# A change to a kernel

A Trainium2 kernel in Tile for eight cores. Each change is traced through the code before it is run; then its result is given, and at the end why.

## The inputs

From the reference program:

~~~python
kernel_name = 'mk_early_fusion_d1_tok_img1024_r4_2694e1'
~~~

The reference program's inputs, by name, type and shape, before any split over the cores:

~~~text
x: bfloat16 [8, 128, 128, 3]
txt: bfloat16 [8, 128, 256]
L0_tok_W: bfloat16 [768, 256]
L0_attn_Wq: bfloat16 [256, 256]
L0_attn_gq: bfloat16 [256]
L0_attn_bq: bfloat16 [256]
L0_attn_Wk: bfloat16 [256, 256]
L0_attn_gk: bfloat16 [256]
L0_attn_bk: bfloat16 [256]
L0_attn_Wv: bfloat16 [256, 256]
L0_attn_gv: bfloat16 [256]
L0_attn_bv: bfloat16 [256]
L0_attn_Wp: bfloat16 [256, 256]
L0_attn_bp: bfloat16 [256]
L0_ffn_W_fc: bfloat16 [1024, 256]
L0_ffn_ln_w: bfloat16 [1024]
L0_ffn_ln_b: bfloat16 [1024]
L0_ffn_W_proj: bfloat16 [256, 1024]
~~~

## The kernel

This version passes the check below.

~~~python
import contextlib
from concourse import mybir, masks
from concourse.replica_groups import (
    PhysicalAddress,
    get_dma_mask_from_physical,
    logical_to_physical_core_id,
)
BF = mybir.dt.bfloat16
F32 = mybir.dt.float32
ALU = mybir.AluOpType
ACT = mybir.ActivationFunctionType
AX = mybir.AxisListType
ET = mybir.EngineType
B = ("core_a", "core_b", "hbm")
NH = 1024
P = 96
def input_shard_spec():
    return {
        "x": (B, None, None, None),
        "txt": (B, None, None),
        "L0_ffn_W_fc": (B, None),
        "L0_ffn_W_proj": (None, B),
        "L0_ffn_ln_w": (B,),
        "L0_ffn_ln_b": (B,),
    }
def rank_address(arm, r):
    phys = logical_to_physical_core_id(arm.logical - arm.logical % 8 + r, arm.node_id_4)
    return PhysicalAddress.from_phys(phys, node_id=arm.node_id_4)
def kernel(tc, ins, outs):
    nc = tc.nc
    out = outs[0]
    V, S, G, T, SP = nc.vector, nc.scalar, nc.gpsimd, nc.tensor, nc.sync
    with contextlib.ExitStack() as es:
        sb = es.enter_context(tc.sbuf_pool(name="sb", bufs=1))
        tp = es.enter_context(tc.psum_pool(name="tp", bufs=2))
        mm = es.enter_context(tc.psum_pool(name="mm", bufs=2))
        big = es.enter_context(tc.psum_pool(name="big", bufs=3))
        st = es.enter_context(tc.psum_pool(name="st", bufs=1))
        es.enter_context(tc.manual_schedule(engines={ET.PE, ET.Activation, ET.DVE, ET.Pool, ET.SP}))
        x_sb = sb.tile([128, 512], BF, name="x_sb")
        wt = sb.tile([112, 8, 256], BF, name="wt")
        hA = sb.tile([P, 256], BF, name="hA")
        hB = sb.tile([P, 256], BF, name="hB")
        wn = sb.tile([128, 4, 2, 256], BF, name="wn")
        wfc = sb.tile([128, 256], BF, name="wfc")
        wpj = sb.tile([128, 2, 128], BF, name="wpj")
        vl = sb.tile([32, 128], BF, name="vl")
        vb = sb.tile([32, 128], BF, name="vb")
        bp = sb.tile([P, 256], BF, name="bp")
        junk = sb.tile([128, 256], BF, name="junk")
        eps = sb.tile([128, 1], F32, name="eps")
        V.memset(junk[:], 0.0)
        V.memset(eps[:], 1e-5)
        scr = sb.tile([128, 1], F32, name="scr")
        S.activation(scr[:], eps[:], ACT.Abs_reciprocal_sqrt)
        V.memset(x_sb[:, 0:64], 0.0)
        V.memset(x_sb[:, 448:512], 0.0)
        V.memset(wt[0:16], 0.0)
        V.memset(vl[:], 0.0)
        V.memset(vb[:], 0.0)
        SP.dma_start(out=x_sb[:, 64:448], in_=ins["x"][0].rearrange("p w c -> p (w c)"))
        SP.dma_start(out=wt[16:112], in_=ins["L0_tok_W"].rearrange("(g p) h -> p g h", g=8))
        SP.dma_start(out=hB[:], in_=ins["txt"][0, 32:128])
        SP.dma_start(out=hA[64:96], in_=ins["txt"][0, 0:32])
        SP.dma_start(out=wfc[:], in_=ins["L0_ffn_W_fc"][:, :])
        SP.dma_start(out=wpj[:], in_=ins["L0_ffn_W_proj"].rearrange("(k p) h -> p k h", p=128))
        for i, n in enumerate("qkv"):
            SP.dma_start(out=wn[:, i], in_=ins["L0_attn_W" + n].rearrange("(k p) d -> p k d", p=128))
        SP.dma_start(out=wn[:, 3], in_=ins["L0_attn_Wp"].rearrange("(k p) d -> p k d", p=128))
        SP.dma_start(out=bp[:], in_=ins["L0_attn_bp"].rearrange("(o d) -> o d", o=1).broadcast_to([P, 256]))
        for i, n in enumerate(("ffn_ln_w", "ffn_ln_b")):
            SP.dma_start(out=vl[i:i + 1], in_=ins["L0_" + n].rearrange("(k p) -> k p", p=128))
        for i, n in enumerate(("gq", "gk", "gv", "bq", "bk", "bv")):
            SP.dma_start(out=vb[2 * i:2 * i + 2], in_=ins["L0_attn_" + n].rearrange("(k p) -> k p", p=128))
        ident = sb.tile([128, 128], BF, name="ident")
        masks.make_identity(nc, ident[:])
        stt = st.tile([128, 512], F32, name="st")
        def warm(n):
            for _ in range(n):
                T.matmul(stt[:, 256:512], junk[:, 0:128], junk[:], start=True, stop=True)
        perm = sb.tile([128, 2, 8, 8], BF, name="perm")
        V.tensor_copy(perm[:], ident[:].rearrange("p (i g t) -> p t g i", g=8, t=2))
        xT = sb.tile([128, 9 * 64], BF, name="xT")
        V.memset(xT[:, 512:576], 0.0)
        ones_f = sb.tile([128, 128], F32, name="ones_f")
        V.memset(ones_f[:], 1.0)
        ones_b = sb.tile([128, 1], BF, name="ones_b")
        V.memset(ones_b[:], 1.0)
        flo = sb.tile([128, 1], F32, name="flo")
        V.memset(flo[:], 0.5e-6 / 8)
        mhalf = sb.tile([128, 6], F32, name="mhalf")
        V.memset(mhalf[:], -0.5)
        gs = sb.tile([128, 8, 2], F32, name="gs")
        bsv = sb.tile([128, 8, 6], F32, name="bsv")
        bs = sb.tile([128, 8, 8], F32, name="bs")
        wg = sb.tile([128, 8, 518], BF, name="wg")
        fg = [sb.tile([P, 7, 256], BF, name="fg%d" % c) for c in range(2)]
        cc_es = contextlib.ExitStack()
        cc = cc_es.enter_context(tc.collective(
            replica_groups=[list(range(8))],
            shared_outs=[gs[:], bsv[:], bs[:], wg[:], fg[0][:], fg[1][:]], sems=7))
        g = sb.tile([128, 8, 2, P + 1], BF, name="g")
        G.memset(g[:, :, :, P:P + 1], 1.0)
        qT = sb.tile([128, 518], BF, name="qT")
        G.memset(qT[:, 512:518], 1.0)
        bmask = sb.tile([128, 2, 128], BF, name="bmask")
        G.memset(bmask[:], 0.25)
        bm3 = bmask[:].rearrange("p a (j e) -> p a j e", e=16)
        G.affine_select(out=bm3, in_=bm3, pattern=[[0, 2], [-16, 8], [0, 16]], compare_op=ALU.is_ge, fill=0.0,
                        base=0, channel_multiplier=1)
        G.affine_select(out=bm3, in_=bm3, pattern=[[0, 2], [16, 8], [0, 16]], compare_op=ALU.is_ge, fill=0.0,
                        base=15, channel_multiplier=-1)
        xnT = sb.tile([128, 2, 2 * P], BF, name="xnT")
        s6 = sb.tile([P, 4, 6], F32, name="s6")
        mv = sb.tile([P, 4, 2], F32, name="mv")
        rs = sb.tile([P, 4], F32, name="rs")
        xn = sb.tile([P, 4, 256], BF, name="xn")
        def ln_rstd(i):
            S.activation(rs[:, i:i + 1], mv[:, i, 1:2], ACT.Abs_reciprocal_sqrt, bias=eps[:P])
        def ln_apply(src, i):
            V.tensor_scalar(xn[:, i], src, mv[:, i, 0:1], rs[:, i:i + 1], op0=ALU.subtract, op1=ALU.mult)
        def ln_T(p, i):
            for k in range(2):
                T.transpose(p[:, k], xn[:, i, k * 128:(k + 1) * 128], ident[:P, :P])
        warm(9)
        for t in range(2):
            p = tp.tile([128, 8, 64], F32, name="tp")
            pv = p[:].rearrange("c g (i j) -> c g i j", j=8)
            for j in range(8):
                c0 = 64 + 48 * j - (16, 64)[t]
                T.matmul(pv[:, :, :, j], x_sb[:, c0:c0 + 128], perm[:, t], start=True, stop=True)
            sl = slice(64 * t, 64 * t + 64)
            for h in range(2):
                (V.tensor_copy if t == 0 else S.copy)(
                    xT[sl, 256 * h:256 * h + 256], p[sl, 4 * h:4 * h + 4].rearrange("c g k -> c (g k)"))
        warm(3)
        hp = mm.tile([P, 256], F32, name="mm")
        for gi in range(8):
            T.matmul(hp[:], xT[0:112, gi * 64:gi * 64 + P], wt[:, gi], start=(gi == 0), stop=(gi == 7))
        V.bn_stats(s6[:, 1], hB[:])
        V.bn_aggr(mv[:, 1], s6[:, 1])
        ln_rstd(1)
        ln_apply(hB[:], 1)
        V.bn_stats(s6[64:96, 0], hA[64:96])
        pB = mm.tile([128, 2, P], BF, name="mm")
        ln_T(pB, 1)
        gl = sb.tile([128, 2], F32, name="gl")
        ab = sb.tile([128, 256], BF, name="ab")
        S.activation(ab[:], wfc[:], ACT.Abs, accum_out=gl[:, 0:1])
        S.activation(ab[:], wpj[:].rearrange("p k h -> p (k h)"), ACT.Abs, accum_out=gl[:, 1:2])
        cc.remote_dma_broadcast_einops(gs[:], gl[:], remote_sem=cc.sems[0], repeat="R p f -> S p R f")
        cc.wait_inc(cc.sems[0], 16, acquire=[gs[:]])
        wT = sb.tile([128, 4, 2, 256], BF, name="wT")
        def w_T(w, pool, name, copy):
            p = pool.tile([128, 2, 256], BF, name=name)
            for k in range(2):
                for eb in range(2):
                    T.transpose(p[:, k, eb * 128:(eb + 1) * 128],
                                wn[:, w, eb, k * 128:(k + 1) * 128], ident[:])
            return lambda: copy(wT[:, w], p[:])
        ev_q = w_T(0, tp, "tp", S.copy)
        ev_k = w_T(1, tp, "tp", S.copy)
        ev_v = w_T(2, big, "big", V.tensor_copy)
        qkv = [None] * 3
        for w in (2, 0, 1):
            qkv[w] = big.tile([128, 2, 2 * P], F32, name="big")
        bst = sb.tile([128, 4, 6], F32, name="bst")
        bl = sb.tile([128, 8], F32, name="bl")
        blv = sb.tile([128, 6], F32, name="blv")
        V.memset(blv[:], 0.0)
        def qkv_mm(w, eb, c):
            for k in range(2):
                T.matmul(qkv[w][:, eb, c * P:(c + 1) * P], wT[:, w, k, eb * 128:(eb + 1) * 128],
                         xnT[:, k, c * P:(c + 1) * P], start=(k == 0), stop=(k == 1))
        V.bn_stats(s6[0:64, 0], hp[0:64])
        V.bn_aggr(mv[:, 0], s6[:, 0])
        S.copy(hA[0:64], hp[0:64])
        ln_rstd(0)
        ev_q()
        V.tensor_copy(xnT[:, :, P:2 * P], pB[:])
        ln_apply(hA[:], 0)
        ev_v()
        pA = mm.tile([128, 2, P], BF, name="mm")
        T.matmul(stt[:, 0:16], ones_f[:], gs[:].rearrange("p r f -> p (r f)"), start=True, stop=True)
        ln_T(pA, 0)
        ev_p = w_T(3, tp, "tp", S.copy)
        V.tensor_copy(xnT[:, :, 0:P], pA[:])
        th = sb.tile([128, 2, 8], F32, name="th")
        tpos = sb.tile([128, 2], F32, name="tpos")
        for i in range(2):
            S.activation(th[:, i], stt[:, 0:16].rearrange("p (r f) -> p f r", f=2)[:, i], ACT.Identity,
                         scale=0.5 / (256 * NH), bias=flo[:], accum_out=tpos[:, i:i + 1])
        ev_k()
        ev_p()
        for w, c in ((2, 1), (0, 1), (2, 0), (0, 0), (1, 1), (1, 0)):
            for eb in range(2):
                qkv_mm(w, eb, c)
        qn = sb.tile([128, 2, 256], BF, name="qn")
        qb = sb.tile([128, 2, 256], BF, name="qb")
        ws = (wfc[:], wpj[:].rearrange("p k h -> p (k h)"))
        qa = sb.tile([128, 256], BF, name="qa")
        def q_lo(i):
            V.tensor_scalar(qb[:, i], ws[i], -1.0, tpos[:, i:i + 1], op0=ALU.mult, op1=ALU.is_gt)
        q_lo(0)
        V.tensor_scalar(qa[:], ws[0], tpos[:, 0:1], None, op0=ALU.is_gt)
        q_lo(1)
        G.tensor_sub(qn[:, 0], qa[:], qb[:, 0])
        sq = sb.tile([128, 4, 2 * P], BF, name="sq")
        e2 = sb.tile([128, 2], F32, name="e2")
        bl3 = bl[:].rearrange("p (j t) -> p j t", t=2)
        for eb in range(2):
            S.activation(sq[:, 2 * eb], qkv[1][:, eb], ACT.Identity, scale=1.0 / 192, accum_out=bl3[:, 2 + eb, 0:1])
            S.activation(sq[:, 2 * eb + 1], qkv[1][:, eb], ACT.Square, scale=192.0 ** -0.5,
                         accum_out=bl3[:, 2 + eb, 1:2])
        for eb in range(2):
            V.bn_stats(bst[:, eb], qkv[2][:, eb])
        for eb in range(2):
            V.bn_aggr(blv[:, 3 * eb:3 * eb + 2], bst[:, eb])
        cc.remote_dma_broadcast_einops(bsv[:], blv[:], remote_sem=cc.sems[6], repeat="R p f -> S p R f")
        cc.wait_inc(cc.sems[6], 16, acquire=[bsv[:]])
        for eb in range(2):
            V.bn_stats(bst[:, 2 + eb], qkv[0][:, eb])
        for eb in range(2):
            V.bn_aggr(bl3[:, eb], bst[:, 2 + eb])
        V.tensor_mul(e2[:], bl3[:, 0:2, 0], bl3[:, 0:2, 0])
        V.tensor_add(bl3[:, 0:2, 1], bl3[:, 0:2, 1], e2[:])
        cc.remote_dma_broadcast_einops(bs[:], bl[:], remote_sem=cc.sems[1], repeat="R p f -> S p R f")
        cc.wait_inc(cc.sems[1], 16, acquire=[bs[:]])
        qp = [tp.tile([128, 2, 128], BF, name="tp")]
        def q_T(i):
            for k in range(2):
                T.transpose(qp[i][:, k], qn[:, i, k * 128:(k + 1) * 128], ident[:])
        q_T(0)
        S.copy(qT[:, 0:256], qp[0][:].rearrange("p a b -> p (a b)"))
        py = []
        def residual(h):
            py.append(mm.tile([P, 256], F32, name="mm"))
            T.matmul(py[-1][:], ident[:P, :P], h[:], start=True, stop=False)
            T.matmul(py[-1][:], ident[:P, :P], bp[:], start=False, stop=False)
        residual(hA)
        vp = mm.tile([128, 2, 32], BF, name="mm")
        for i, t in enumerate((vl, vb)):
            T.transpose(vp[:, i], t[:], ident[:32, :32])
        lnv = sb.tile([128, 1], F32, name="lnv")
        lnvb = sb.tile([128, 2], BF, name="lnvb")
        gm = sb.tile([128, 2, 6], F32, name="gm")
        b4 = sb.tile([128, 6], F32, name="b4")
        S.activation(b4[:], vp[:, 1, 6:12], ACT.Copy, scale=4.0, bias=-4.0)
        S.mul(gm[:, 0], vp[:, 1, 0:6], 4.0 * 8 ** 0.5)
        S.mul(lnv[:], vp[:, 0, 0:1], NH ** 0.5)
        S.mul(lnvb[:, 0:1], vp[:, 0, 0:1], NH ** 0.5)
        S.copy(lnvb[:, 1:2], vp[:, 0, 1:2])
        S.activation(scr[:], eps[:], ACT.Sigmoid)
        qp.append(tp.tile([128, 2, 128], BF, name="tp"))
        bsum = sb.tile([128, 2, 6], F32, name="bsum")
        bv = sb.tile([128, 6], F32, name="bv")
        br = sb.tile([128, 6], F32, name="br")
        sc = sb.tile([128, 2, 6], F32, name="sc")
        bi = sb.tile([128, 6], F32, name="bi")
        v_, qk_ = slice(4, 6), slice(0, 4)
        def var(js, step):
            if step == 0:
                V.scalar_tensor_tensor(bv[:, js], bsum[:, 0, js], 1.0 / 8, bsum[:, 0, js], op0=ALU.mult, op1=ALU.mult)
            elif step == 1:
                V.tensor_sub(bv[:, js], bsum[:, 1, js], bv[:, js])
            else:
                V.tensor_scalar(bv[:, js], bv[:, js], 0.0, 8e-5, op0=ALU.max, op1=ALU.add)
        def bpow(js):
            G.tensor_tensor(br[:, js], bv[:, js], mhalf[:, 0:2], op=ALU.pow)
        def gmean(js):
            V.scalar_tensor_tensor(gm[:, 1, js], bsum[:, 0, js], 1.0 / 8, gm[:, 0, js], op0=ALU.mult, op1=ALU.mult)
        def coef_s(js, n=2):
            V.tensor_mul(sc[:, :, js], gm[:, :, js], br[:, js].unsqueeze(1).broadcast_to([128, 2, n]))
        def coef_b(js):
            V.tensor_sub(bi[:, js], b4[:, js], sc[:, 1, js])
        qpT = sb.tile([128, 256], BF, name="qpT")
        pub = stt[:, 80:84]
        qps = qp[1][:].rearrange("p a b -> p (a b)")
        bv3 = bsv[:].rearrange("p r (e t) -> p r e t", t=3)
        V.tensor_mul(bv3[:, :, :, 2], bv3[:, :, :, 0], bv3[:, :, :, 0])
        V.tensor_reduce(bsum[:, 0, v_], bv3[:, :, :, 0].rearrange("p r e -> p e r"), axis=AX.X, op=ALU.add)
        V.tensor_reduce(bsum[:, 1, v_], bv3[:, :, :, 1:3].rearrange("p r e t -> p e r t"), axis=AX.XY, op=ALU.add)
        for step in range(3):
            var(v_, step)
        bpow(v_)
        V.scalar_tensor_tensor(qn[:, 1], ws[1], tpos[:, 1:2], qb[:, 1], op0=ALU.is_gt, op1=ALU.subtract)
        warm(8)
        q_T(1)
        residual(hB)
        V.tensor_reduce(bsum[:, :, qk_], bs[:].rearrange("p r (j t) -> p t j r", t=2), axis=AX.X, op=ALU.add)
        var(qk_, 0)
        gmean(v_)
        var(qk_, 1)
        coef_s(v_)
        var(qk_, 2)
        for eb in range(2):
            bpow(slice(eb, 4, 2))
        coef_b(v_)
        V.tensor_copy(qpT[:], qps)
        V.tensor_scalar(qT[:, 256:512], qps, lnv[:], None, op0=ALU.mult)
        gmean(qk_)
        for k in range(2):
            T.matmul(pub[:, 2 * k:2 * k + 2], qpT[:, k * 128:(k + 1) * 128], lnvb[:], start=True, stop=True)
        V.tensor_copy(qT[:, 513:517], pub[:])
        cc.remote_dma_broadcast_einops(wg[:], qT[:], remote_sem=cc.sems[2], repeat="R p f -> S p R f")
        cc.wait_inc(cc.sems[2], 16, acquire=[wg[:]])
        coef_s(slice(0, 4, 2))
        coef_b(slice(0, 4, 2))
        vT = sb.tile([128, 2, 2 * P], BF, name="vT")
        qs = sb.tile([128, 2, 2 * P], BF, name="qs")
        ks = sb.tile([128, 2, 2 * P], BF, name="ks")
        vs = sb.tile([P, 2, 2, 128], BF, name="vs")
        vv = sb.tile([128, 2, 128], BF, name="vv")
        M = sb.tile([128, 2, 256], BF, name="M")
        qk = sb.tile([128, 2, 2 * P], BF, name="qk")
        def sig(d, w, eb):
            j = 2 * w + eb
            S.activation(d[:, eb], qkv[w][:, eb], ACT.Sigmoid, bias=bi[:, j:j + 1], scale=sc[:, 0, j:j + 1])
        pt = [tp.tile([P, 2, 128], BF, name="tp") for _ in range(2)]
        pm = []
        for eb in range(2):
            sig(vT, 2, eb)
            for c in range(2):
                T.transpose(pt[eb][:, c], vT[:, eb, c * P:(c + 1) * P], ident[:])
            V.tensor_copy(vs[:, eb], pt[eb][:])
            if eb == 0:
                coef_s(slice(1, 4, 2))
            else:
                coef_b(slice(1, 4, 2))
        for eb in range(2):
            sig(qs, 0, eb)
            sig(ks, 1, eb)
        pvv = (stt[:, 0:128], big.tile([128, 128], F32, name="big")[:])
        for eb in range(2):
            for c in range(2):
                T.matmul(pvv[eb], vs[:, eb, c], vs[:, eb, c], start=(c == 0), stop=(c == 1))
            V.tensor_mul(vv[:, eb], pvv[eb], bmask[:, eb])
        V.tensor_mul(qk[:, 0], qs[:, 0], ks[:, 0])
        for eb in range(2):
            pm.append(tp.tile([128, 256], F32, name="tp"))
            T.matmul(pm[eb][:], vv[:, eb], wT[:, 3, eb], start=True, stop=True)
        V.tensor_copy(M[:, 0], pm[0][:])
        V.tensor_mul(qk[:, 1], qs[:, 1], ks[:, 1])
        S.copy(M[:, 1], pm[1][:])
        for c in range(2):
            for eb in range(2):
                T.matmul(py[c][:], qk[:, eb, c * P:(c + 1) * P], M[:, eb], start=False, stop=(eb == 1))
        x2T = sb.tile([128, 2, 2 * P], BF, name="x2T")
        ubf = sb.tile([128, 4], F32, name="ubf")
        ubc = sb.tile([128, 4], BF, name="ubc")
        V.bn_stats(s6[:, 2], py[0][:])
        V.bn_aggr(mv[:, 2], s6[:, 2])
        ln_rstd(2)
        V.bn_stats(s6[:, 3], py[1][:])
        V.bn_aggr(mv[:, 3], s6[:, 3])
        ln_rstd(3)
        S.activation(scr[:], eps[:], ACT.Gelu)
        warm(7)
        ln_apply(py[0][:], 2)
        V.tensor_reduce(ubf[:], wg[:, :, 513:517].rearrange("p r f -> p f r"), axis=AX.X, op=ALU.add)
        G.tensor_copy(ubc[:], ubf[:])
        seen = sb.tile([128, 4], F32, name="seen")
        for i, t in enumerate((gs, bsv, bs, wg)):
            G.tensor_copy(seen[:, i:i + 1], t[:, 0, 0:1])
        p2 = [tp.tile([128, 2, P], BF, name="tp") for _ in range(2)]
        ln_T(p2[0], 2)
        def half(k):
            ks_ = slice(128 * k, 128 * k + 128)
            V.tensor_scalar(xn[:, 3, ks_], py[1][:, ks_], mv[:, 3, 0:1], rs[:, 3:4], op0=ALU.subtract, op1=ALU.mult)
        half(0)
        V.tensor_copy(x2T[:, :, 0:P], p2[0][:])
        half(1)
        junk2 = sb.tile([P, P], BF, name="junk2")
        s2 = sb.tile([P, 2], F32, name="s2")
        pg = []
        pu = stt[:].rearrange("p (f a b) -> p f a b", f=2, b=128)
        def rows():
            for f in range(2):
                for k in range(2):
                    T.matmul(pu[:, f, k], ubc[:, 2 * k + f:2 * k + f + 1].broadcast_to([128, 128]), ident[:],
                             start=True, stop=True)
        def ffn1(c, j4):
            cs = slice(c * P, (c + 1) * P)
            if True:
                pf = big.tile([128, 4, P], F32, name="big")
                for i in range(4):
                    for k in range(2):
                        T.matmul(pf[:, i], wg[:, 4 * j4 + i, k * 128:(k + 1) * 128], x2T[:, k, cs],
                                 start=(k == 0), stop=(k == 1))
                js = slice(4 * j4, 4 * j4 + 4)
                S.activation(g[:, js, c, 0:P], pf[:], ACT.Gelu)
        ss = []
        def ffn_stats(c):
            ss.append(big.tile([P, P + 1], F32, name="big"))
            for j in range(8):
                T.matmul(ss[c][:], g[:, j, c, 0:P], g[:, j, c], start=(j == 0), stop=(j == 7))
        def ffn2(c, js, h=None):
            hs = slice(None) if h is None else slice(128 * h, 128 * h + 128)
            if js[0] == 0:
                pg.append(mm.tile([P, 256], F32, name="mm") if h else tp.tile([P, 256], F32, name="tp"))
            for j in js:
                T.matmul(pg[-1][:, hs], g[:, j, c, 0:P], wg[:, j, 256:512][:, hs], start=(j == 0),
                         stop=(c == 1 and j == 7))
        mu = sb.tile([P, 2, 256], BF, name="mu")
        mg = sb.tile([P, 2], F32, name="mg")
        vg = sb.tile([P, 2], F32, name="vg")
        rg = sb.tile([P, 2], F32, name="rg")
        f2 = [sb.tile([P, 256], BF, name="f2%d" % c) for c in range(2)]
        def ffn_var(c):
            c1 = slice(c, c + 1)
            s1 = ss[c][:, P:P + 1]
            V.tensor_scalar(mg[:, c1], s1, -1.0 / NH, None, op0=ALU.mult)
            V.scalar_tensor_tensor(junk2[:], ss[c][:, 0:P], NH * 1e-5, ident[:P, :P], op0=ALU.add, op1=ALU.mult,
                                   accum_out=s2[:, c1])
            V.tensor_scalar(vg[:, c1], s1, mg[:, c1], None, op0=ALU.mult)
            V.tensor_scalar(vg[:, c1], s2[:, c1], vg[:, c1], NH * 1e-5, op0=ALU.add, op1=ALU.max)
            G.tensor_tensor(rg[:, c1], vg[:, c1], mhalf[:P, c1], op=ALU.pow)
        def ffn_mean(c):
            S.activation(mu[:, c], ub[:P, 0:256], ACT.Copy, scale=mg[:, c:c + 1])
        def ffn_center(c, hs=slice(None)):
            T.matmul(pg[-1][:, hs], ident[:P, :P], mu[:, c, hs], start=False, stop=(c == 0))
        def ffn_out(c, p, hs=slice(None)):
            V.scalar_tensor_tensor(f2[c][:, hs], p[:, hs], rg[:, c:c + 1], hb[:, c, hs], op0=ALU.mult, op1=ALU.add)
        def send(c):
            o = out[:, c * P:(c + 1) * P, :].rearrange("r p f -> p r f")
            for arm in tc.SwitchCoreId([ET.Pool, ET.SP], n=128):
                me = arm.logical % 8
                to = rank_address(arm, 0)
                if me:
                    mask = get_dma_mask_from_physical(arm.pa.phys, to.phys)
                    cc.remote_dma(fg[c][:, me - 1], f2[c][:], remote_sem=cc.sems[3 + c], pid=to.pnc,
                                  routing_id=to.rid, dma_engine_mask=mask,
                                  local_sem=None if c else cc.sems[5])
                    if c:
                        cc.wait_inc(cc.sems[5], bin(mask).count("1"), acquire_for_writing=[f2[0][:]],
                                    block_collective=True)
                else:
                    n = sum(bin(get_dma_mask_from_physical(rank_address(arm, r).phys, to.phys)).count("1")
                            for r in range(1, 8))
                    SP.dma_start(out=o[:, 0], in_=f2[c][:])
                    cc.wait_inc(cc.sems[3 + c], n, acquire=[fg[c][:]])
                    SP.dma_start(out=o[:, 1:8], in_=fg[c][:])
        ub = sb.tile([128, 512], BF, name="ub")
        hb = sb.tile([P, 2, 256], F32, name="hb")
        rows()
        ffn1(0, 0)
        ln_T(p2[1], 3)
        V.tensor_copy(x2T[:, :, P:2 * P], p2[1][:])
        V.tensor_copy(ub[:], stt[:])
        for c in range(2):
            V.tensor_add(hb[:, c], py[c][:], ub[:P, 256:512])
        ffn1(0, 1)
        ffn1(1, 0)
        ffn1(1, 1)
        ffn_stats(0)
        ffn2(0, range(2))
        ffn_stats(1)
        ffn2(0, range(2, 8))
        ffn_var(0)
        ffn_mean(0)
        ffn_var(1)
        ffn_mean(1)
        ffn_center(0)
        ffn_out(0, pg[0])
        send(0)
        for h in range(2):
            hs = slice(128 * h, 128 * h + 128)
            ffn2(1, range(7), h)
            ffn_center(1, hs)
            ffn2(1, range(7, 8), h)
            ffn_out(1, pg[-1], hs)
        send(1)
        cc_es.close()
~~~

## The check

Each version is built for the chip and then run in the instruction-level simulator with its race detector on. The run must end, and the outputs must be finite and agree with the reference within bounds. A version can fail by a data race, a semaphore race, a deadlock, NaN or inf, wrong values, a read of memory that it has not written, or a refusal by the build. The simulator fills memory that was never written with NaN and refuses most reads of bytes that still belong to an earlier tile. Tile gives a tile its slot at its first write; tiles of one tag take their slots in the order in which the code first writes them, while other ready work may be reordered; a deadlock over slots is found when the kernel is built. The race detector takes semaphore waits and drains, with what follows from them, as order. Queue order serves between TensorE's matmuls and transposes, except in the row-tile case below; on another engine it does not order a compute instruction's write after an earlier compute instruction's read, whatever the distance. It also counts as data races, when nothing orders them, two engines on one PSUM bank and 32-partition quadrant, reads included; two matmuls from different row tiles of one tiling mode into one bank and quadrant; and two Pool instructions in which different Q7 cores both read or both write the same 16 partitions, the cores being counted from each operand's start partition. A wait on an engine's compute instruction covers its earlier compute instructions. Most reads of SBUF or PSUM bytes last written under another tensor's name are refused, padding included.

## Change 1, to the kernel above

~~~diff
--- before.py
+++ after.py
@@ -91,14 +91,23 @@
         mhalf = sb.tile([128, 6], F32, name="mhalf")
         V.memset(mhalf[:], -0.5)
         gs = sb.tile([128, 8, 2], F32, name="gs")
-        bsv = sb.tile([128, 8, 6], F32, name="bsv")
-        bs = sb.tile([128, 8, 8], F32, name="bs")
+        bsv = sb.tile([128, 9, 2, 3], F32, name="bsv")
+        bs = sb.tile([128, 9, 4, 3], F32, name="bs")
+        bl = sb.tile([128, 4, 3], F32, name="bl")
+        blv = sb.tile([128, 2, 3], F32, name="blv")
+        G.memset(blv[:, :, 0], 1.0)
+        G.memset(bl[:, :, 0], 1.0)
+        G.memset(bl[:, 2, 0:1], 192.0)
+        for t, j in ((bsv, 2), (bs, 4)):
+            G.memset(t[:, 8], 0.0)
+            G.memset(t[:, 8, :, 2], 8e-5)
+        G.memset(bs[:, 8, 2, 2:3], 8 * 192e-5)
         wg = sb.tile([128, 8, 518], BF, name="wg")
         fg = [sb.tile([P, 7, 256], BF, name="fg%d" % c) for c in range(2)]
         cc_es = contextlib.ExitStack()
         cc = cc_es.enter_context(tc.collective(
             replica_groups=[list(range(8))],
-            shared_outs=[gs[:], bsv[:], bs[:], wg[:], fg[0][:], fg[1][:]], sems=7))
+            shared_outs=[gs[:], bsv[:, 0:8], bs[:, 0:8], wg[:], fg[0][:], fg[1][:]], sems=7))
         g = sb.tile([128, 8, 2, P + 1], BF, name="g")
         G.memset(g[:, :, :, P:P + 1], 1.0)
         qT = sb.tile([128, 518], BF, name="qT")
@@ -164,10 +173,7 @@
         qkv = [None] * 3
         for w in (2, 0, 1):
             qkv[w] = big.tile([128, 2, 2 * P], F32, name="big")
-        bst = sb.tile([128, 4, 6], F32, name="bst")
-        bl = sb.tile([128, 8], F32, name="bl")
-        blv = sb.tile([128, 6], F32, name="blv")
-        V.memset(blv[:], 0.0)
+        bst = sb.tile([128, 5, 6], F32, name="bst")
         def qkv_mm(w, eb, c):
             for k in range(2):
                 T.matmul(qkv[w][:, eb, c * P:(c + 1) * P], wT[:, w, k, eb * 128:(eb + 1) * 128],
@@ -205,27 +211,26 @@
         V.tensor_scalar(qa[:], ws[0], tpos[:, 0:1], None, op0=ALU.is_gt)
         q_lo(1)
         G.tensor_sub(qn[:, 0], qa[:], qb[:, 0])
-        sq = sb.tile([128, 4, 2 * P], BF, name="sq")
-        e2 = sb.tile([128, 2], F32, name="e2")
-        bl3 = bl[:].rearrange("p (j t) -> p j t", t=2)
-        for eb in range(2):
-            S.activation(sq[:, 2 * eb], qkv[1][:, eb], ACT.Identity, scale=1.0 / 192, accum_out=bl3[:, 2 + eb, 0:1])
-            S.activation(sq[:, 2 * eb + 1], qkv[1][:, eb], ACT.Square, scale=192.0 ** -0.5,
-                         accum_out=bl3[:, 2 + eb, 1:2])
+        sq = sb.tile([128, 2, 2 * P], BF, name="sq")
+        S.activation(sq[:, 0], qkv[1][:, 0], ACT.Identity, scale=-1.0 / 192, accum_out=bl[:, 2, 1:2])
+        S.activation(sq[:, 1], qkv[1][:, 0], ACT.Square, bias=bl[:, 2, 1:2], accum_out=bl[:, 2, 2:3])
         for eb in range(2):
             V.bn_stats(bst[:, eb], qkv[2][:, eb])
         for eb in range(2):
-            V.bn_aggr(blv[:, 3 * eb:3 * eb + 2], bst[:, eb])
-        cc.remote_dma_broadcast_einops(bsv[:], blv[:], remote_sem=cc.sems[6], repeat="R p f -> S p R f")
-        cc.wait_inc(cc.sems[6], 16, acquire=[bsv[:]])
-        for eb in range(2):
-            V.bn_stats(bst[:, 2 + eb], qkv[0][:, eb])
-        for eb in range(2):
-            V.bn_aggr(bl3[:, eb], bst[:, 2 + eb])
-        V.tensor_mul(e2[:], bl3[:, 0:2, 0], bl3[:, 0:2, 0])
-        V.tensor_add(bl3[:, 0:2, 1], bl3[:, 0:2, 1], e2[:])
-        cc.remote_dma_broadcast_einops(bs[:], bl[:], remote_sem=cc.sems[1], repeat="R p f -> S p R f")
-        cc.wait_inc(cc.sems[1], 16, acquire=[bs[:]])
+            V.bn_aggr(blv[:, eb, 1:3], bst[:, eb])
+        cc.remote_dma_broadcast_einops(bsv[:, 0:8].rearrange("p r e t -> p r (e t)"),
+                                       blv[:].rearrange("p e t -> p (e t)"), remote_sem=cc.sems[6],
+                                       repeat="R p f -> S p R f")
+        cc.wait_inc(cc.sems[6], 16, acquire=[bsv[:, 0:8]])
+        locs = ((0, 0, 0), (0, 1, 1), (1, 1, 3))
+        for n, (w, eb, j) in enumerate(locs):
+            V.bn_stats(bst[:, 2 + n], qkv[w][:, eb])
+        for n, (w, eb, j) in enumerate(locs):
+            V.bn_aggr(bl[:, j, 1:3], bst[:, 2 + n])
+        cc.remote_dma_broadcast_einops(bs[:, 0:8].rearrange("p r e t -> p r (e t)"),
+                                       bl[:].rearrange("p e t -> p (e t)"), remote_sem=cc.sems[1],
+                                       repeat="R p f -> S p R f")
+        cc.wait_inc(cc.sems[1], 16, acquire=[bs[:, 0:8]])
         qp = [tp.tile([128, 2, 128], BF, name="tp")]
         def q_T(i):
             for k in range(2):
@@ -246,66 +251,53 @@
         gm = sb.tile([128, 2, 6], F32, name="gm")
         b4 = sb.tile([128, 6], F32, name="b4")
         S.activation(b4[:], vp[:, 1, 6:12], ACT.Copy, scale=4.0, bias=-4.0)
-        S.mul(gm[:, 0], vp[:, 1, 0:6], 4.0 * 8 ** 0.5)
+        S.mul(gm[:, 0], vp[:, 1, 0:6], 4.0)
+        S.mul(gm[:, 1], vp[:, 1, 0:6], -4.0)
+        S.mul(gm[:, 1, 2:3], vp[:, 1, 2:3], 4.0)
         S.mul(lnv[:], vp[:, 0, 0:1], NH ** 0.5)
         S.mul(lnvb[:, 0:1], vp[:, 0, 0:1], NH ** 0.5)
         S.copy(lnvb[:, 1:2], vp[:, 0, 1:2])
         S.activation(scr[:], eps[:], ACT.Sigmoid)
         qp.append(tp.tile([128, 2, 128], BF, name="tp"))
-        bsum = sb.tile([128, 2, 6], F32, name="bsum")
-        bv = sb.tile([128, 6], F32, name="bv")
+        ag = sb.tile([128, 6, 2], F32, name="ag")
+        nm = sb.tile([128, 6], F32, name="nm")
         br = sb.tile([128, 6], F32, name="br")
-        sc = sb.tile([128, 2, 6], F32, name="sc")
+        sc = sb.tile([128, 6], F32, name="sc")
         bi = sb.tile([128, 6], F32, name="bi")
-        v_, qk_ = slice(4, 6), slice(0, 4)
-        def var(js, step):
-            if step == 0:
-                V.scalar_tensor_tensor(bv[:, js], bsum[:, 0, js], 1.0 / 8, bsum[:, 0, js], op0=ALU.mult, op1=ALU.mult)
-            elif step == 1:
-                V.tensor_sub(bv[:, js], bsum[:, 1, js], bv[:, js])
-            else:
-                V.tensor_scalar(bv[:, js], bv[:, js], 0.0, 8e-5, op0=ALU.max, op1=ALU.add)
-        def bpow(js):
-            G.tensor_tensor(br[:, js], bv[:, js], mhalf[:, 0:2], op=ALU.pow)
-        def gmean(js):
-            V.scalar_tensor_tensor(gm[:, 1, js], bsum[:, 0, js], 1.0 / 8, gm[:, 0, js], op0=ALU.mult, op1=ALU.mult)
-        def coef_s(js, n=2):
-            V.tensor_mul(sc[:, :, js], gm[:, :, js], br[:, js].unsqueeze(1).broadcast_to([128, 2, n]))
-        def coef_b(js):
-            V.tensor_sub(bi[:, js], b4[:, js], sc[:, 1, js])
+        def aggr(j):
+            V.bn_aggr(ag[:, j], bsv[:, :, j - 4] if j >= 4 else bs[:, :, j])
+            G.tensor_tensor(br[:, j:j + 1], ag[:, j, 1:2], mhalf[:, j:j + 1], op=ALU.pow)
+        def means(j0, j1, st):
+            V.tensor_mul(nm[:, j0:j1:st], ag[:, j0:j1:st, 0], gm[:, 1, j0:j1:st])
+        def coef(j):
+            js = slice(j, j + 1)
+            V.scalar_tensor_tensor(bi[:, js], nm[:, js], br[:, js], b4[:, js], op0=ALU.mult, op1=ALU.add)
+            V.tensor_mul(sc[:, js], gm[:, 0, js], br[:, js])
         qpT = sb.tile([128, 256], BF, name="qpT")
         pub = stt[:, 80:84]
         qps = qp[1][:].rearrange("p a b -> p (a b)")
-        bv3 = bsv[:].rearrange("p r (e t) -> p r e t", t=3)
-        V.tensor_mul(bv3[:, :, :, 2], bv3[:, :, :, 0], bv3[:, :, :, 0])
-        V.tensor_reduce(bsum[:, 0, v_], bv3[:, :, :, 0].rearrange("p r e -> p e r"), axis=AX.X, op=ALU.add)
-        V.tensor_reduce(bsum[:, 1, v_], bv3[:, :, :, 1:3].rearrange("p r e t -> p e r t"), axis=AX.XY, op=ALU.add)
-        for step in range(3):
-            var(v_, step)
-        bpow(v_)
+        aggr(4)
+        aggr(5)
         V.scalar_tensor_tensor(qn[:, 1], ws[1], tpos[:, 1:2], qb[:, 1], op0=ALU.is_gt, op1=ALU.subtract)
-        warm(8)
+        means(4, 6, 1)
         q_T(1)
         residual(hB)
-        V.tensor_reduce(bsum[:, :, qk_], bs[:].rearrange("p r (j t) -> p t j r", t=2), axis=AX.X, op=ALU.add)
-        var(qk_, 0)
-        gmean(v_)
-        var(qk_, 1)
-        coef_s(v_)
-        var(qk_, 2)
-        for eb in range(2):
-            bpow(slice(eb, 4, 2))
-        coef_b(v_)
+        aggr(0)
+        coef(4)
+        aggr(2)
         V.tensor_copy(qpT[:], qps)
+        coef(5)
         V.tensor_scalar(qT[:, 256:512], qps, lnv[:], None, op0=ALU.mult)
-        gmean(qk_)
         for k in range(2):
             T.matmul(pub[:, 2 * k:2 * k + 2], qpT[:, k * 128:(k + 1) * 128], lnvb[:], start=True, stop=True)
+        means(0, 4, 2)
+        aggr(1)
+        aggr(3)
         V.tensor_copy(qT[:, 513:517], pub[:])
         cc.remote_dma_broadcast_einops(wg[:], qT[:], remote_sem=cc.sems[2], repeat="R p f -> S p R f")
         cc.wait_inc(cc.sems[2], 16, acquire=[wg[:]])
-        coef_s(slice(0, 4, 2))
-        coef_b(slice(0, 4, 2))
+        coef(0)
+        means(1, 4, 2)
         vT = sb.tile([128, 2, 2 * P], BF, name="vT")
         qs = sb.tile([128, 2, 2 * P], BF, name="qs")
         ks = sb.tile([128, 2, 2 * P], BF, name="ks")
@@ -315,7 +307,7 @@
         qk = sb.tile([128, 2, 2 * P], BF, name="qk")
         def sig(d, w, eb):
             j = 2 * w + eb
-            S.activation(d[:, eb], qkv[w][:, eb], ACT.Sigmoid, bias=bi[:, j:j + 1], scale=sc[:, 0, j:j + 1])
+            S.activation(d[:, eb], qkv[w][:, eb], ACT.Sigmoid, bias=bi[:, j:j + 1], scale=sc[:, j:j + 1])
         pt = [tp.tile([P, 2, 128], BF, name="tp") for _ in range(2)]
         pm = []
         for eb in range(2):
@@ -323,18 +315,19 @@
             for c in range(2):
                 T.transpose(pt[eb][:, c], vT[:, eb, c * P:(c + 1) * P], ident[:])
             V.tensor_copy(vs[:, eb], pt[eb][:])
+            coef(2 - eb)
+        for eb in range(2):
+            sig(qs, 0, eb)
             if eb == 0:
-                coef_s(slice(1, 4, 2))
-            else:
-                coef_b(slice(1, 4, 2))
-        for eb in range(2):
-            sig(qs, 0, eb)
-            sig(ks, 1, eb)
+                sig(ks, 1, eb)
         pvv = (stt[:, 0:128], big.tile([128, 128], F32, name="big")[:])
         for eb in range(2):
             for c in range(2):
                 T.matmul(pvv[eb], vs[:, eb, c], vs[:, eb, c], start=(c == 0), stop=(c == 1))
             V.tensor_mul(vv[:, eb], pvv[eb], bmask[:, eb])
+            if eb == 0:
+                coef(3)
+                sig(ks, 1, 1)
         V.tensor_mul(qk[:, 0], qs[:, 0], ks[:, 0])
         for eb in range(2):
             pm.append(tp.tile([128, 256], F32, name="tp"))
@@ -360,8 +353,8 @@
         V.tensor_reduce(ubf[:], wg[:, :, 513:517].rearrange("p r f -> p f r"), axis=AX.X, op=ALU.add)
         G.tensor_copy(ubc[:], ubf[:])
         seen = sb.tile([128, 4], F32, name="seen")
-        for i, t in enumerate((gs, bsv, bs, wg)):
-            G.tensor_copy(seen[:, i:i + 1], t[:, 0, 0:1])
+        for i, t in enumerate((gs[:, 0, 0:1], bsv[:, 0, 0, 0:1], bs[:, 0, 0, 0:1], wg[:, 0, 0:1])):
+            G.tensor_copy(seen[:, i:i + 1], t)
         p2 = [tp.tile([128, 2, P], BF, name="tp") for _ in range(2)]
         ln_T(p2[0], 2)
         def half(k):
@@ -421,25 +414,27 @@
             T.matmul(pg[-1][:, hs], ident[:P, :P], mu[:, c, hs], start=False, stop=(c == 0))
         def ffn_out(c, p, hs=slice(None)):
             V.scalar_tensor_tensor(f2[c][:, hs], p[:, hs], rg[:, c:c + 1], hb[:, c, hs], op0=ALU.mult, op1=ALU.add)
-        def send(c):
-            o = out[:, c * P:(c + 1) * P, :].rearrange("r p f -> p r f")
+        def send():
+            o = [out[:, c * P:(c + 1) * P, :].rearrange("r p f -> p r f") for c in range(2)]
             for arm in tc.SwitchCoreId([ET.Pool, ET.SP], n=128):
                 me = arm.logical % 8
                 to = rank_address(arm, 0)
                 if me:
                     mask = get_dma_mask_from_physical(arm.pa.phys, to.phys)
-                    cc.remote_dma(fg[c][:, me - 1], f2[c][:], remote_sem=cc.sems[3 + c], pid=to.pnc,
-                                  routing_id=to.rid, dma_engine_mask=mask,
-                                  local_sem=None if c else cc.sems[5])
-                    if c:
-                        cc.wait_inc(cc.sems[5], bin(mask).count("1"), acquire_for_writing=[f2[0][:]],
-                                    block_collective=True)
+                    for c in range(2):
+                        cc.remote_dma(fg[c][:, me - 1], f2[c][:], remote_sem=cc.sems[3 + c], pid=to.pnc,
+                                      routing_id=to.rid, dma_engine_mask=mask,
+                                      local_sem=None if c else cc.sems[5])
+                    cc.wait_inc(cc.sems[5], bin(mask).count("1"), acquire_for_writing=[f2[0][:]],
+                                block_collective=True)
                 else:
                     n = sum(bin(get_dma_mask_from_physical(rank_address(arm, r).phys, to.phys)).count("1")
                             for r in range(1, 8))
-                    SP.dma_start(out=o[:, 0], in_=f2[c][:])
-                    cc.wait_inc(cc.sems[3 + c], n, acquire=[fg[c][:]])
-                    SP.dma_start(out=o[:, 1:8], in_=fg[c][:])
+                    for c in range(2):
+                        SP.dma_start(out=o[c][:, 0], in_=f2[c][:])
+                    for c in range(2):
+                        cc.wait_inc(cc.sems[3 + c], n, acquire=[fg[c][:]])
+                        SP.dma_start(out=o[c][:, 1:8], in_=fg[c][:])
         ub = sb.tile([128, 512], BF, name="ub")
         hb = sb.tile([P, 2, 256], F32, name="hb")
         rows()
@@ -453,21 +448,20 @@
         ffn1(1, 0)
         ffn1(1, 1)
         ffn_stats(0)
-        ffn2(0, range(2))
+        ffn2(0, range(3))
         ffn_stats(1)
-        ffn2(0, range(2, 8))
+        ffn2(0, range(3, 8))
         ffn_var(0)
         ffn_mean(0)
         ffn_var(1)
         ffn_mean(1)
         ffn_center(0)
         ffn_out(0, pg[0])
-        send(0)
         for h in range(2):
             hs = slice(128 * h, 128 * h + 128)
             ffn2(1, range(7), h)
             ffn_center(1, hs)
             ffn2(1, range(7, 8), h)
             ffn_out(1, pg[-1], hs)
-        send(1)
+        send()
         cc_es.close()
~~~

### Trace

1. The hunks, in order.
 - Hunk 1: `bsv` becomes [128,9,2,3] and `bs` [128,9,4,3]. `bl` and `blv` move up and become triples. Pool memsets fill the count fields and row 8. `shared_outs` now lists `bsv[:, 0:8]` and `bs[:, 0:8]`.
 - Hunk 2: `bst` grows to five records; the `blv` memset goes.
 - Hunk 3: local statistics. k half 0 goes to ScalarE, the other three to `bn_stats`. Broadcast operands are rearranged slices.
 - Hunk 4: `gm` factors change; `aggr`, `means`, `coef` replace the variance helpers; `warm(8)` goes.
 - Hunks 5 and 6: `sc` is 2-D; the coefficient order and the place of `sig(ks, 1, 1)` move.
 - Hunk 7: the `seen` reads are reindexed.
 - Hunks 8 and 9: one `send()` replaces two, and `ffn2(0, ...)` splits at 3.

2. Hunk 1, are all bytes written before the nine-row reads? `V.bn_aggr(ag[:, j], bsv[:, :, j - 4] ...)` reads rows 0 to 8. Rows 0 to 7 come from eight cores, six floats each. Row 8 comes from `G.memset(t[:, 8], 0.0)` and then `G.memset(t[:, 8, :, 2], 8e-5)`. The overlapping memsets are same-engine writes that start at partition 0, so each Q7 core overwrites only its own 16 partitions, and Tile records the write-after-write. Peers write rows 0 to 7 only, so a remote write never meets row 8. Every byte has a writer under its own name.

3. Source bytes of the broadcasts. `blv[:, :, 0]` is memset to 1.0, and `blv[:, eb, 1:3]` is written by `bn_aggr` for eb 0 and 1: six of six columns. For `bl`, column 0 is 1.0 with record 2 set to 192.0. `locs` fills records 0, 1 and 3, and record 2 gets columns 1 and 2 from the two `accum_out` operands: twelve of twelve. The removed `V.memset(blv[:], 0.0)` covered only the old third columns, whose place the written counts and pairs now take.

4. Shapes of the broadcasts. `bsv[:, 0:8].rearrange("p r e t -> p r (e t)")` is [128,8,6] with row step 6, against a [128,6] source. For `bs` it is [128,8,12] against [128,12]. Groups `e t` are contiguous, so both merges are legal views. The pattern "R p f -> S p R f" still sees eight ranks, and semaphores 6 and 1 are still each waited at 16. Each acquire names the same eight rows that the DMA writes.

5. Hunk 3 on ScalarE. The first activation sums with scale -1/192, so `bl[:, 2, 1]` is minus the mean. The second, `ACT.Square, bias=bl[:, 2, 1:2]`, sums (x - mean)^2 over 192 columns. Does it read a stale bias? The VectorE page of the Trainium skill warns that a ScalarE accumulator output read at once as the next instruction's `scale` operand is stale without a semaphore. Here `accum_out` and `bias` are declared operands on one tile, so the dependency tracker sees a read after a write and Tile owns the wait. The output tile `sq` shrinks to two halves, indexed 0 and 1. Accumulation is into F32.

6. PSUM banks. ScalarE reads `qkv[1][:, 0]`, and later VectorE runs `bn_stats(bst[:, 4], qkv[1][:, 1])`. [2,192] F32 is 1536 bytes, one bank, so both halves share it. The PSUM page calls two engines on one bank and quadrant a collision, reads included. Can they overlap? Both accesses are within one tensor, and Tile serialises same-bank pairs of different engines there, so VectorE waits for ScalarE's second pass. ScalarE waits for nothing later, so no cycle forms. `bst` indices run 0, 1, 2, 3, 4, within five.

7. Arithmetic for a count-1 record. A triple is count, mean, count times variance. Eight records (1, m, v) and (0, 0, 8e-5) give total 8, mean of m, and (sum v + sum (m - mean)^2 + 8e-5)/8, which is variance plus 1e-5. The old value was 8 var + 8e-5, raised to -0.5 and scaled by 4·8^0.5; the new one uses 4.0. They agree. For record 2, counts total 1536 and the extra is 8·192e-5 = 0.01536, again 1e-5. The code does not print `bn_aggr`'s own formula; the triple layout is inferred from its six-value records. Is an odd number of triples, with a step of 6 or 12, legal? Twenty-seven elements are nine whole triples, and a strided 3-D operand fits the 4-D layout. The Trainium skill gives no further rule for it.

8. Signs. `gm[:, 1]` is -4g, then `gm[:, 1, 2:3]` is +4g. `nm` for j=2 is (-mean)(+4g), for the others mean·(-4g). `bi = nm*br + b4` equals the old `b4 - gm*mean*br`. Index order q0 q1 k0 k1 v0 v1 matches `j = 2 * w + eb` and the `locs` entries 0, 1, 3.

9. Coefficients before use. `means(4, 6, 1)` follows `aggr(4)` and `aggr(5)`, then `coef(4)` and `coef(5)`, so both `sig(vT, 2, eb)` have operands. `means(0, 4, 2)` follows `aggr(0)` and `aggr(2)`; `means(1, 4, 2)` follows `aggr(1)` and `aggr(3)`. `coef(0)` precedes the loop; `coef(2 - eb)` gives 2, then 1; the next sigmoids are j=0, 2, 1. `coef(3)` precedes `sig(ks, 1, 1)`. Every `bi` and `sc` column is written before its read. `br[:, j:j+1]` uses `mhalf[:, j:j+1]`, j at most 5 of 6 columns, all SBUF, so Pool is legal.

10. Slot cycle over `big`? `pvv[1]` is the fourth tile after the v-weight transpose and needs a freed `qkv` slot at its first matmul, in trip eb=1. `qkv[2]` had its last read in `sig(vT, 2, 1)`, before. `sig(ks, 1, 1)` is also written before that matmul, in trip eb=0, and depends on `coef(3)`, which queues on VectorE behind the `vv[:, 0]` product. That product needs `pvv[0]` in `stt`, no new slot. `qk[:, 1]` is read later still. The chain moves forward only.

11. The loss of `warm(8)`: it wrote `stt[:, 256:512]`, and the later `tensor_copy(ub[:], stt[:])` comes after `rows()`, whose four matmuls cover all 512 columns. `pub` uses 80:84 with its own start flags. The `tp` order qp0, qp1, pt, pt, pm, pm is unchanged.

12. `send()`. On a non-root core f2[0] is sent with semaphore 5, then f2[1], then semaphore 5 is waited at the mask's bit count: the same sequence as across the two old calls. On the root, f2[0] and f2[1] go to row 0, then semaphore 3 is waited at n before rows 1 to 7 of half 0, and semaphore 4 likewise. Distinct semaphores serve the halves, and output ranges are disjoint. Root waits on senders only; senders wait on their own send.

13. `ffn2(0, range(3))` starts at 0 and allocates `pg`; `range(3, 8)` begins at 3 and does not. Together they cover j 0 to 7 once, and `ss` sits in its own bank. `seen` copies are [128,1] each.

14. Weighing: no fault was followed to failure. The riskiest new access is `bn_aggr` over nine strided triples with a zero count; the row-8 memsets and the division by 8 or 1536 close it, leaving only the builder's acceptance of that shape and of sliced `shared_outs` as residual doubt. The forecast is a pass.

Verdict before the run: it passes the check (chance of passing: 80 in 100).

### Result

The version passed the check.

## Why change 1 passed

A near version read memory that it had not written, or went out of bounds:

~~~text
concourse.bass_interp.WorkerFailure: Worker process crashed during simulation: 1 (exit code 1), 2 (exit code 1), 4 (exit code 1), 6 (exit code 1), 7 (exit code 1), 8 (exit code 1)
Worker 1 raised RuntimeError: Attempt to read data for sbuf tensor bi_377 (id: 60) accessed memory that's uninitialized
(The other workers' errors are in this exception's `raised`, and on stderr.)
~~~

From that version to this one:

~~~diff
--- before.py
+++ after.py
@@ -319,5 +319,6 @@
         for eb in range(2):
             sig(qs, 0, eb)
-            sig(ks, 1, eb)
+            if eb == 0:
+                sig(ks, 1, eb)
         pvv = (stt[:, 0:128], big.tile([128, 128], F32, name="big")[:])
         for eb in range(2):
@@ -327,4 +328,5 @@
             if eb == 0:
                 coef(3)
+                sig(ks, 1, 1)
         V.tensor_mul(qk[:, 0], qs[:, 0], ks[:, 0])
         for eb in range(2):
~~~

The near version broke in the coefficients. The old code formed `sc` and `bi` two columns at a time; now each `coef(j)` writes one column of each, and a sigmoid for index j reads `bi[:, j:j + 1]` and `sc[:, j:j + 1]`. Each call must therefore be written before its sigmoid.

`coef(4)` and `coef(5)` come before the v sigmoids. `coef(0)` precedes the loop, and `coef(2 - eb)` supplies 2, then 1. The next loop issues `sig(qs, 0, 0)`, `sig(ks, 1, 0)` and `sig(qs, 0, 1)`, which are indices 0, 2 and 1. Index 3 is written only by `coef(3)`, inside the `pvv` loop at eb 0, and `sig(ks, 1, 1)` now stands directly after it.

In the near version `sig(ks, 1, eb)` ran unguarded, so at eb 1 it read `bi[:, 3:4]` before `coef(3)` was written in the code. A dependency on a later write cannot be formed, and the run stopped with tensor `bi_377` "uninitialized". The guard `if eb == 0:` and the moved call are the whole difference. The rule, that in straight code and unrolled Python loops a read finds only writes placed earlier in the code, comes from the code and this message.

The trace in hindsight. Step 9 decided it: it matched each `coef` to its sigmoid and placed `coef(3)` before `sig(ks, 1, 1)`, the point on which the near version failed. Step 10 says "fourth tile after the v-weight transpose"; it is right, since `qkv` takes three `big` tiles and `pvv[1]` is the next. Step 7's arithmetic recounts: 8e-5/8 gives 1e-5, and the step itself says "(sum v + sum (m - mean)^2 + 8e-5)/8, which is variance plus 1e-5", correct since row 8 contributes 8e-5 once. Step 3 is wrong in one detail that changes nothing: the removed `V.memset(blv[:], 0.0)` wrote all six columns of `blv`, and the third columns were only the ones that nothing else wrote. Step 7 rested on an inferred triple layout for `bn_aggr`; the pass settles in the simulator that nine triples, the zero count and the sliced `shared_outs` are accepted. It settles nothing about the chip.

To carry over. When a change splits a batched coefficient write into per-column calls, list every column read in code order and find its writer earlier in the code, trip by trip through each loop.
